# A change to a kernel

A Trainium2 kernel in raw Bass. Each change is traced through the code before it is run; then its result is given, and at the end why.

## The inputs

From the reference program:

~~~python
kernel_name = 'mk_decoder_preln_d2_seqx_r8_7674d2'
~~~

The reference program's inputs, by name, type and shape:

~~~text
x: float32 [16, 64, 256]
ctx_2048: float32 [16, 64, 256]
pos_BxS2: int32 [16, 64]
itok_BxS_4096_4607: int32 [16, 64]
mask_BxS2_ik0: int32 [16, 64]
L0_attn_Wqkv_w: float32 [768, 256]
L0_attn_Wqkv_b: float32 [768]
L0_attn_out_w: float32 [256, 256]
L0_attn_out_b: float32 [256]
L0_xattn_Wq: float32 [256, 256]
L0_xattn_bq: float32 [256]
L0_xattn_Wk: float32 [256, 256]
L0_xattn_bk: float32 [256]
L0_xattn_Wv: float32 [256, 256]
L0_xattn_bv: float32 [256]
L0_xattn_Wo: float32 [256, 256]
L0_xattn_bo: float32 [256]
L0_xattn_ln_gamma: float32 [256]
L0_xattn_ln_beta: float32 [256]
L0_xattn_residual_scale: float32 []
L0_ffn_norm_w: float32 [256]
L0_ffn_gate_w: float32 [32, 256]
L0_ffn_w13: float32 [32, 256, 256]
L0_ffn_w2: float32 [32, 128, 256]
L0_ffn_shared_gate_w: float32 [256, 128]
L0_ffn_shared_up_w: float32 [256, 128]
L0_ffn_shared_down_w: float32 [128, 256]
L1_attn_w_qkv: float32 [768, 256]
L1_attn_w_o: float32 [256, 256]
L1_xattn_Wq: float32 [2048, 256]
L1_xattn_Wk: float32 [512, 256]
L1_xattn_Wv: float32 [512, 256]
L1_xattn_Wo: float32 [256, 2048]
L1_xattn_q_norm_w: float32 [128]
L1_xattn_k_norm_w: float32 [128]
L1_ffn_gate_w: float32 [64, 256]
L1_ffn_gu_w: float32 [64, 128, 256]
L1_ffn_dp_w: float32 [64, 256, 64]
L1_ffn_sh_gate_w: float32 [64, 256]
L1_ffn_sh_up_w: float32 [64, 256]
L1_ffn_sh_down_w: float32 [256, 64]
L1_ffn_sh_gate1_w: float32 [1, 256]
~~~

## The kernel

This version passes the check below. Parts that the changes do not touch are left out, as marked.

~~~python
import numpy as np
import concourse.bass as bass
from concourse import mybir
from contextlib import ExitStack
F32 = mybir.dt.float32
F16 = mybir.dt.float16
BF16 = mybir.dt.bfloat16
I32 = mybir.dt.int32
U32 = mybir.dt.uint32
ALU = mybir.AluOpType
ACT = mybir.ActivationFunctionType
AX = mybir.AxisListType
P = 128
B, S, D = 16, 64, 256
NT = B * S // P
DC = D // P
H = 16
HD = D // H
HG = P // HD
QH = 64 // HD
NP = H // 2
OW = 2 * (HD + 1)
QSCALE = float(HD) ** -0.5
H_UP, W_UP = 32.0, 64.0
PASSES = ((0, 0), (1, 0), (0, 1))
class Store:
# ... lines 27 to 30 left out
    def sb(self, name, shape, dt=F32):
        return self.stack.enter_context(self.nc.sbuf_tensor(name, shape, dt))
# ... lines 33 to 41 left out
    def sems(self, prefix, names):
        return [self.sem(f"{prefix}_{n}") for n in names.split()]
# ... lines 44 to 47 left out
def looped(eng, body, tiles=NT):
    with eng.Fori(0, tiles // 2) as i:
        body(i * 2, 0)
        body(i * 2 + 1, 1)
def skewed(eng, early, mixed, late):
    early(0, 0)
    mixed(0, 0, 1, 1)
    with eng.Fori(0, (NT - 4) // 2) as i:
        mixed(i * 2 + 1, 1, i * 2 + 2, 0)
        mixed(i * 2 + 2, 0, i * 2 + 3, 1)
    mixed(NT - 3, 1, NT - 2, 0)
    mixed(NT - 2, 0, NT - 1, 1)
# ... lines 60 to 74 stand in the diff
        hT = sb(f"{tag}hT", [P, 2, DC, P])
        qT = sb(f"{tag}qT", [P, 2, DC, P])
        KB = sb(f"{tag}KB", [P, DC, QH, P])
        V2 = sb(f"{tag}V2", [P, 2, NP, 2, OW])
        sc = sb(f"{tag}sc", [P, 2, H, S])
        rs = sb(f"{tag}rs", [P, 3, H])
        cn = sb(f"{tag}cn", [P, 2, D])
        cT = sb(f"{tag}cT", [P, 2, DC, P])
# ... lines 83 to 97 stand in the diff
        p_t = ps(f"{tag}pt", [P, 2, 512])
        p_v = ps(f"{tag}pv", [P, 512])
        p_o = ps(f"{tag}po", [P, 512])
        p_qg = p_q[:, 0:D].rearrange("p (g t) -> p g t", g=DC)
        p_kg = p_k[:, 0:D].rearrange("p (g t) -> p g t", g=DC)
        p_h = p_v[:, D:2 * D].rearrange("p (c t) -> p c t", c=DC)
        p_tp = p_t[:, :, :].rearrange("p a (n t) -> p (a n) t", t=P)
        p_sc = p_s[:, :, :].rearrange("p a (h k) -> p (a h) k", k=S)
        p_st = p_s[:, :, :].rearrange("p a (n t) -> p a n t", t=P)
        O = p_o[:, 0:NP * OW].rearrange("p (h d) -> p h d", d=HD + 1)
        (var_ok, rstd_ok, hn_ok, turned, hT_ok, qk_ok, q_out, k_out, v_ok, v_out, s_ok, s_out,
         exp_ok, pt_ok, pt_out, o_ok, o_out, ct_ok, ct_out, proj_ok, zeroed, dve_step, max_ok,
         dvar_ok, drstd_ok, r_step, l_step, res_ok, pool_step, ready, xb_ok) = m.sems(
            tag, "var_ok rstd_ok hn_ok turned hT_ok qk_ok q_out k_out v_ok v_out s_ok s_out"
                 " exp_ok pt_ok pt_out o_ok o_out ct_ok ct_out proj_ok zeroed dve_step max_ok"
                 " dvar_ok drstd_ok r_step l_step res_ok pool_step ready xb_ok")
        block = m.stack.enter_context(nc.Block())
        if ahead:
            block.sync(ahead)
# ... lines 117 to 124 stand in the diff
                col = par * (HD + 1) + HD
                pool.memset(V2[64 * par:64 * par + 64, :, :, :, col:col + 1], 1.0).then_inc(zeroed, 1)
            def root(n):
                u = n % 2
                pool.wait_ge(var_ok, n + 1)
# ... lines 130 to 177 stand in the diff
                act.wait_ge(turned, n + 1)
                act.activation(hT[:, n % 2, :, :], p_h, ACT.Copy).then_inc(hT_ok, 1)
            def q_copy(n):
                u = n % 2
                act.wait_ge(qk_ok, n + 1)
                if causal:
# ... lines 184 to 195 stand in the diff
                    ins = act.activation(sc[:, u, h, :], p_sc[:, h, :], ACT.Exp, bias=nb[:, h:h + 1], scale=QSCALE)
                ins.then_inc(exp_ok, 1)
            def pt_copy(n):
                act.wait_ge(pt_ok, n + 1)
                act.activation(PT[:, n % 2, :, :], p_tp, ACT.Copy).then_inc(pt_out, 1)
# ... lines 201 to 254 stand in the diff
                                  start=True, stop=False, skip_group_check=True)
# ... lines 256 to 262 stand in the diff
                                                KB[rows, g, :, ts], start=not causal, stop=True, skip_group_check=causal)
                        else:
                            for par in range(2):
                                for r in range(2):
                                    rows = slice(64 * r, 64 * r + 64)
                                    ins = pe.matmul(p_st[S * par:S * par + S, r, 2 * g:2 * g + 2, ts],
                                                    qT[rows, u, g, ts], KB[rows, g, par:QH:2, ts], start=True, stop=True)
                ins.then_inc(s_ok, 1)
            def turn_probs(n):
                pe.wait_ge(exp_ok, n + 1)
                for j in range(NP):
# ... lines 274 to 280 stand in the diff
                    pe.wait_ge(res_ok, n)
                E = sc[:, u, :, :].rearrange("p (a c) k -> p a (c k)", c=2)
                for j in range(NP):
                    pr = pair_of(j)
                    for b in range(2):
                        lhs = (E if cross else PT[:, u, :, :])[:, j, S * b:S * b + S]
                        ins = pe.matmul(p_o[S * b:S * b + S, OW * pr:OW * pr + OW], lhs, V2[:, u, pr, b, :], start=True, stop=True)
                ins.then_inc(o_ok, 1)
            def turn_ctx(n):
                pe.wait_ge(o_out, n + 1)
                for c in range(DC):
                    ins = pe.transpose(p_o[:, P * c:P * c + P], cn[:, n % 2, P * c:P * c + P], ident[:, :])
                ins.then_inc(ct_ok, 1)
# ... lines 294 to 335 stand in the diff
                dve.tensor_scalar(mv[:, u, 2:3], mv[:, u, 1:2], 1e-5, None, ALU.add).then_inc(var_ok, 1)
# ... lines 337 to 343 stand in the diff
                    src, mask = bcast(p_kg[:, g, :], 1, QH), bcast(hmask[:, :], 2, P)
# ... lines 345 to 351 stand in the diff
                dve.wait_ge(v_ok, n + 1)
                for b in range(2):
                    for par in range(2):
                        src = p_v[S * b:S * b + S, 0:D].rearrange("p (n a d) -> p n a d", a=2, d=HD)[:, :, par, :]
                        dst_ = V2[64 * par:64 * par + 64, u, :, b, par * (HD + 1):par * (HD + 1) + HD]
# ... lines 357 to 373 stand in the diff
                dve.tensor_reduce(mx[:, :], p_sc, AX.X, ALU.max).then_inc(max_ok, 1)
                dve.wait_ge(max_ok, n + 1)
# ... lines 376 to 444 stand in the diff
    return 16 * len(pairs)
XH, KVH, XD = 16, 4, 128
XSCALE = float(1.0 / np.sqrt(np.float32(XD)))
RH = XD // 2
KEYS = 2 * S
NTAB = B + NT
TWO_PI = 6.283185307179586
PI_A = float(np.frombuffer(np.array([np.float32(TWO_PI).view(np.uint32) & 0xFFFF8000], np.uint32).tobytes(), np.float32)[0])
PI_B = float(np.frombuffer(np.array([np.float32(TWO_PI - PI_A).view(np.uint32) & 0xFFFF8000], np.uint32).tobytes(), np.float32)[0])
PI_C = float(np.float32(TWO_PI - PI_A - PI_B))
ROUND = 12582912.0
PI_MAX = 3.1415925
class Split:
    COLS = DC * (XH + 2 * KVH) * XD
    def __init__(self, g, loaded):
        self.raw = g.sb("xraw", [P, self.COLS])
        self.parts = g.sb("xparts", [P, 2, self.COLS], F16)
        self.loaded, self.high_ok, self.low_ok = loaded, g.sem("xw_high_ok"), g.sem("xw_low_ok")
    def share(self, n):
        return bass.ds(n * (self.COLS // NT), self.COLS // NT)
    def high(self, act, n):
        if type(n) is int and n == 0:
            act.wait_ge(self.loaded, 64)
        act.activation(self.parts[:, 0, self.share(n)], self.raw[:, self.share(n)], ACT.Copy, scale=W_UP)
        act.activation(self.raw[:, self.share(n)], self.raw[:, self.share(n)], ACT.Copy, scale=W_UP).then_inc(self.high_ok, 1)
    def low(self, pool, n):
        pool.wait_ge(self.high_ok, n + 1)
        pool.tensor_tensor(self.parts[:, 1, self.share(n)], self.raw[:, self.share(n)], self.parts[:, 0, self.share(n)],
                           ALU.subtract).then_inc(self.low_ok, 1)
# ... lines 474 to 477 left out
class RopeTables:
    def __init__(self, g, a, room):
# ... lines 480 to 489 left out
        self.loaded, self.step, self.trig, self.made = (g.sem(f"tab_{n}") for n in ("loaded", "step", "trig", "made"))
        self.steps = 0
# ... lines 492 to 496 left out
    def then(self, dve, ins):
        self.steps += 1
        ins.then_inc(self.step, 1)
        dve.wait_ge(self.step, self.steps)
    def angles(self, dve):
        ang, turns = self.ang[:, :, :], self.turns[:, :, :]
        dve.wait_ge(self.loaded, 64)
# ... lines 504 to 537 left out
def attention128(nc, C, w):
    x, ident, neghalf, ctxT = C["x"], C["ident"], C["neghalf"], C["ctxT"]
    tc, ts = C["rope"].tab_c, C["rope"].tab_s
    m = Store(nc)
    NSQ = XH + 2 * KVH
    with m.stack:
        sb, ps = m.sb, m.ps
        wq, wk, wv, wo, loaded = (w[k] for k in ("wq", "wk", "wv", "wo", "loaded"))
        st = sb("xst", [P, 2, 6])
        mv = sb("xmv", [P, 2, 4])
        hn = sb("xhn", [P, 2, D])
# ... lines 549 to 559 left out
        E = sb("xE", [P, XH, KEYS])
        mx = sb("xmx", [P, XH])
        nb = sb("xnb", [P, XH])
        sm = sb("xsm", [P, XH])
        rc = sb("xrc", [P, XH])
        PT = sb("xPT", [P, 2, 4, P])
# ... lines 566 to 569 left out
        p_o = [ps(f"xpo{i}", [P, 512]) for i in range(2)]
        (stat_ok, var_ok, rstd_ok, hn_ok, ctx_ok, r_ok, sq_ok, rope_ok, v_out, add_ok, ms_ok, sr_ok, ss_ok,
         scaled, t_ok, t_out, s_ok, max_ok, nb_ok, exp_ok, rc_ok, e_ok, o_ok, o_out, proj_ok, x_ok, high_ok, chigh_ok) = m.sems(
# ... lines 573 to 586 left out
        def _(pool):
            def root(n, u):
                pool.wait_ge(var_ok, n + 1)
                pool.tensor_tensor(mv[:, u, 3:4], mv[:, u, 2:3], neghalf[:, 0:1], ALU.pow).then_inc(rstd_ok, 1)
            def add(n, k):
                pool.wait_ge(rope_ok, n * 6 + k + 1)
                blk = qr[:, 4 * k:4 * k + 4, :]
                pool.tensor_tensor(blk, blk, t2[:, k % 2, :, :], ALU.add).then_inc(add_ok, 1)
# ... lines 595 to 617 left out
        def _(act):
            def turned(j, dst, src):
                act.wait_ge(t_ok, j + 1)
                act.activation(dst, src, ACT.Copy).then_inc(t_out, 1)
            def own(t):
                return t.rearrange("p c (b k) -> p c b k", b=2)
            def h_out(n, u, j, bank):
                act.wait_ge(t_ok, j + 1)
                act.activation(hs[:, u, 0, :, :], p_t[bank][:, 0:DC, :], ACT.Copy, scale=H_UP)
                act.activation(kv[:, u, 0, :, :, S:KEYS], own(p_t[bank][:, 0:DC, :]), ACT.Copy, scale=H_UP).then_inc(high_ok, 1)
                act.activation(kv[:, u, 0, :, :, 0:S], own(ctxT[:, :, bass.ds(n * P, P)]), ACT.Copy, scale=H_UP).then_inc(chigh_ok, 1)
# ... lines 629 to 637 left out
            def v_copy(n, u, k):
                act.wait_ge(r_ok, n * 8 + k + 1)
                act.activation(V[:, u, (k - 5) // 2, :, :], p_r[k % 2][:, :, :], ACT.Copy, scale=1.0 / (H_UP * W_UP)).then_inc(v_out, 1)
            def exps(n, k):
# ... lines 642 to 646 left out
                ins.then_inc(exp_ok, 1)
            def pt_copy(n, k, j, bank):
                turned(j, PT[:, k % 2, :, :], p_t[bank][:, :, :])
            def o_copy(n, u, k):
                act.wait_ge(o_ok, n * 4 + k + 1)
                act.activation(OT[:, 8 * (k % 2):8 * (k % 2) + 8, k // 2, :],
                               p_o[(u + k) % 2][:, :].rearrange("p (h q) -> p h q", q=S), ACT.Copy).then_inc(o_out, 1)
# ... lines 654 to 715 left out
        def _(pe):
            def turn_h(n, u, j, bank):
                pe.wait_ge(hn_ok, n + 1)
# ... lines 719 to 735 left out
            def scores(n, k):
                b, half = k // 2, k % 2
                pe.wait_ge(exp_ok, n * 4 + max(k - 1, 0))
# ... lines 739 to 749 left out
            def pv(n, u, k, j):
# ... lines 751 to 755 left out
                if k == 0:
                    pe.wait_ge(v_out, n * 2 + 2)
# ... lines 758 to 761 left out
            def project(n, u, quarter):
                if quarter == 0:
                    pe.wait_ge(o_out, n * 4 + 4)
                for h in range(4 * quarter, 4 * quarter + 4):
                    ins = pe.matmul(p_o[u][:, 0:D], OT[:, h, :, :].rearrange("p b q -> p (b q)"), wo[:, h, :],
                                    start=(h == 0), stop=(h == XH - 1))
                if quarter == 3:
                    ins.then_inc(proj_ok, 1)
# ... lines 770 to 775 left out
            pe.wait_ge(loaded, 64)
# ... lines 777 to 851 left out
        def _(dve):
            def tile_of(n):
                return x[:, bass.ds(n, 1), :].rearrange("p a d -> p (a d)")
            def norm_a(n, u):
                dve.bn_stats(st[:, u, :], tile_of(n))
                dve.drain()
                dve.bn_aggr(mv[:, u, 0:2], st[:, u, :]).then_inc(stat_ok, 1)
                dve.wait_ge(stat_ok, n + 1)
                dve.tensor_scalar(mv[:, u, 2:3], mv[:, u, 1:2], 1e-5, None, ALU.add).then_inc(var_ok, 1)
            def norm_b(n, u):
                dve.wait_ge(rstd_ok, n + 1)
                dve.tensor_scalar(hn[:, u, :], tile_of(n), mv[:, u, 0:1], mv[:, u, 3:4], ALU.subtract, ALU.mult).then_inc(hn_ok, 1)
            def low(n, u, bank):
                own = lambda t: t.rearrange("p c (b k) -> p c b k", b=2)
                dve.wait_ge(high_ok, n + 1)
                dve.scalar_tensor_tensor(hs[:, u, 1, :, :], p_t[bank][:, 0:DC, :], H_UP, hs[:, u, 0, :, :], ALU.mult, ALU.subtract)
                dve.scalar_tensor_tensor(kv[:, u, 1, :, :, S:KEYS], own(p_t[bank][:, 0:DC, :]), H_UP, kv[:, u, 0, :, :, S:KEYS],
                                         ALU.mult, ALU.subtract).then_inc(t_out, 1)
                dve.wait_ge(chigh_ok, n + 1)
                dve.scalar_tensor_tensor(kv[:, u, 1, :, :, 0:S], own(ctxT[:, :, bass.ds(n * P, P)]), H_UP, kv[:, u, 0, :, :, 0:S],
                                         ALU.mult, ALU.subtract).then_inc(ctx_ok, 1)
            def rope(n, i):
                k = RING[i]
                src, blk = p_r[k % 2], qr[:, 4 * i:4 * i + 4, :]
# ... lines 876 to 881 left out
                dve.tensor_reduce(ss[:, 4 * i:4 * i + 4], sq[:, i % 2, :, :], AX.X, ALU.add).then_inc(ss_ok, 1)
# ... lines 883 to 887 left out
            def mean_square(n, part):
                dve.wait_ge(ss_ok, n * 6 + (4, 6)[part])
                dve.tensor_scalar(sv[:, RMS[part]], ss[:, RMS[part]], 1.0 / XD, 1e-6 * (H_UP * W_UP) ** 2, ALU.mult, ALU.add).then_inc(ms_ok, 1)
# ... lines 891 to 895 left out
            def maxes(n, k):
                c = slice(4 * k, 4 * k + 4)
                dve.wait_ge(s_ok, n * 4 + k + 1)
                dve.tensor_reduce(mx[:, c], p_s[k % 2][:, :, :], AX.X, ALU.max).then_inc(max_ok, 1)
                dve.wait_ge(max_ok, n * 4 + k + 1)
                dve.tensor_scalar(nb[:, c], mx[:, c], -XSCALE, None, ALU.mult).then_inc(nb_ok, 1)
            def normalise(n, k):
                c = slice(4 * k, 4 * k + 4)
                dve.wait_ge(exp_ok, n * 4 + k + 1)
                dve.reciprocal(rc[:, c], sm[:, c]).then_inc(rc_ok, 1)
                dve.wait_ge(rc_ok, n * 4 + k + 1)
                dve.tensor_tensor(E[:, c, :], E[:, c, :], bcast(rc[:, c], 2, KEYS), ALU.mult).then_inc(e_ok, 1)
            def residual(n, u):
                dve.wait_ge(proj_ok, n + 1)
                dve.tensor_tensor(tile_of(n), tile_of(n), p_o[u][:, 0:D], ALU.add).then_inc(x_ok, 1)
# ... lines 911 to 976 left out
def moe_dense(nc, C, a, out):
# ... lines 978 to 980 left out
    with m.stack:
# ... lines 982 to 996 left out
        with r.stack:
            gate = r.sb("m1gate", [P, DC, E1 + 1])
            st = r.sb("m1st", [P, NT, 6])
            mv = r.sb("m1mv", [P, NT, 2])
            ve = r.sb("m1ve", [P, NT])
            rstd = r.sb("m1rstd", [P, NT])
            hn = r.sb("m1hn", [P, 2, D])
            hT = r.sb("m1hT", [P, 2, DC, P])
# ... lines 1005 to 1021 left out
            with nc.Block() as block:
                @block.sync
                def _(sp):
# ... lines 1025 to 1032 left out
                def _(pool):
# ... lines 1034 to 1039 left out
                def _(act):
# ... lines 1041 to 1063 left out
                def _(pe):
                    def turn(n, u):
                        pe.wait_ge(hn_ok, n + 1)
                        if type(n) is not int or n >= 2:
                            pe.wait_ge(lo_ok, n - 1)
                        for c in range(DC):
                            ins = pe.transpose(p_t[u][:, c, :], hn[:, u, P * c:P * c + P], ident[:, :])
                        ins.then_inc(t_ok, 1)
# ... lines 1072 to 1090 left out
                def _(dve):
# ... lines 1092 to 1106 left out
                    def low(n, u):
                        dve.wait_ge(hi_ok, n + 1)
                        cols = bass.ds(n * P, P)
                        dve.scalar_tensor_tensor(hs[:, 1, :, cols], p_t[u][:, :, :], H_UP, hs[:, 0, :, cols],
                                                 ALU.mult, ALU.subtract).then_inc(lo_ok, 1)
# ... lines 1112 to 1138 left out
        with e.stack:
# ... lines 1140 to 1162 left out
            with nc.Block() as block:
                @block.sync
                def _(sp):
# ... lines 1166 to 1178 left out
                    rows = out.rearrange("(n p) d -> p n d", p=P)
# ... lines 1180 to 1184 left out
                def _(pool):
# ... lines 1186 to 1190 left out
                def _(act):
# ... lines 1192 to 1218 left out
                def _(pe):
# ... lines 1220 to 1258 left out
                def _(dve):
# ... lines 1260 to 1289 left out
SLOTS = E0 * CAP
ST = CAP // P
DROPPED = 2.0 ** 20
NROWS = 3
class SlotRows:
    def __init__(self, g, C, rope):
        self.C, self.rope = C, rope
        self.w4 = g.sb("w4", [P, NT, K0])
        self.slot = g.sb("slot", [P, 2, NT, K0], U32)
        self.rows = g.sb("rows", [P, NROWS, K0, D])
        self.fetched = [g.sem(f"fetched{u}") for u in range(NROWS)]
        self.summed = g.sem("summed")
    def fetch(self, pool, n):
        if n >= NROWS:
            pool.wait_ge(self.summed, K0 * (n - NROWS + 1))
        for k in range(K0):
            pool.indirect_dma_start(self.rows[:, n % NROWS, k, :], None, self.C["slots_out"],
                                    bass.IndirectOffsetOnAxis(ap=self.slot[:, 0, n, k:k + 1], axis=0),
                                    bounds_check=SLOTS - 1, oob_is_err=False).then_inc(self.fetched[n % NROWS], 16)
    def add(self, dve, n):
        xt = self.C["x"][:, n, :]
# ... lines 1311 to 1314 left out
def moe_slots(nc, C, a, rows):
# ... lines 1316 to 1319 left out
    with m.stack:
# ... lines 1321 to 1352 left out
        with r.stack:
# ... lines 1354 to 1357 left out
            before = r.sb("m0before", [P, P])
            ones = r.sb("m0ones", [P, P])
            st = r.sb("m0st", [P, NT, 6])
            mv = r.sb("m0mv", [P, NT, 2])
# ... lines 1362 to 1365 left out
            hn = r.sb("m0hn", [P, NT, D])
            hT = r.sb("m0hT", [P, 2, DC, P])
# ... lines 1368 to 1387 left out
            with nc.Block() as block:
                @block.sync
                def _(sp):
# ... lines 1391 to 1399 left out
                def _(pool):
# ... lines 1401 to 1407 left out
                    pool.tensor_tensor(ws[:, 1, :], rs_[:, :], ws[:, 0, :], ALU.subtract).then_inc(sl_ok, 1)
# ... lines 1409 to 1411 left out
                    pool.wait_ge(C["zero_ok"], 16)
# ... lines 1413 to 1416 left out
                def _(act):
                    def inputs(n, u):
                        act.wait_ge(t_ok, n + 1)
                        act.activation(hT[:, u, :, :], p_t[u][:, :, :], ACT.Copy).then_inc(hT_ok, 1)
# ... lines 1421 to 1424 left out
                    def high(w, raw, done):
                        act.activation(w, raw, ACT.Copy, scale=W_UP)
                        act.activation(raw, raw, ACT.Copy, scale=W_UP).then_inc(done, 1)
# ... lines 1428 to 1444 left out
                def _(pe):
                    def turn(n, u):
                        pe.wait_ge(h2_ok, n + 1)
                        if type(n) is not int or n >= 2:
                            pe.wait_ge(lo_ok, n - 1)
                        for c in range(DC):
                            ins = pe.transpose(p_t[u][:, c, :], h2[:, bass.ds(n, 1), P * c:P * c + P].rearrange("p a d -> p (a d)"), ident[:, :])
                        ins.then_inc(t_ok, 1)
                    def route(n, u):
                        pe.wait_ge(hT_ok, n + 1)
# ... lines 1455 to 1470 left out
                    pe.wait_ge(loaded, 64)
# ... lines 1472 to 1480 left out
                def _(dve):
# ... lines 1482 to 1488 left out
                    dve.tensor_scalar(ve[:, :], mv[:, :, 1], 1e-5, None, ALU.add).then_inc(var_ok, 1)
                    dve.wait_ge(rstd_ok, 1)
                    dve.tensor_tensor(ms[:, :], mv[:, :, 1], rstd[:, :], ALU.mult).then_inc(step, 1)
# ... lines 1492 to 1494 left out
                    dve.tensor_scalar(ms[:, :], ms[:, :], 1e-6, None, ALU.add).then_inc(ms_ok, 1)
                    def norm(n, u):
                        dve.tensor_scalar(hn[:, bass.ds(n, 1), :].rearrange("p a d -> p (a d)"),
                                          x[:, bass.ds(n, 1), :].rearrange("p a d -> p (a d)"),
                                          mv[:, bass.ds(n, 1), 0:1].rearrange("p a b -> p (a b)"), rstd[:, bass.ds(n, 1)],
                                          ALU.subtract, ALU.mult).then_inc(hn_ok, 1)
                        dve.wait_ge(rr_ok, 1)
                        dve.wait_ge(hn_ok, n + 1)
# ... lines 1503 to 1505 left out
                    def low(n, u):
                        dve.wait_ge(hi_ok, n + 1)
                        cols = bass.ds(n * P, P)
                        dve.scalar_tensor_tensor(hs[:, 1, :, cols], p_t[u][:, :, :], H_UP, hs[:, 0, :, cols],
                                                 ALU.mult, ALU.subtract).then_inc(lo_ok, 1)
# ... lines 1511 to 1515 left out
                    def choose(g):
# ... lines 1517 to 1522 left out
                        dve.tensor_tensor(df[:, tiles, :], top[:, tiles, 0:K0], top[:, tiles, 0:1].to_broadcast([P, HT, K0]),
                                          ALU.subtract).then_inc(df_ok, 1)
# ... lines 1525 to 1554 left out
                    dve.wait_ge(loaded, 64)
# ... lines 1556 to 1563 left out
        with e.stack:
# ... lines 1565 to 1593 left out
            with nc.Block() as block:
                @block.sync
                def _(sp):
# ... lines 1597 to 1624 left out
                def _(pool):
# ... lines 1626 to 1637 left out
                def _(act):
# ... lines 1639 to 1670 left out
                def _(pe):
# ... lines 1672 to 1692 left out
                    def turn(k, u):
                        pe.wait_ge(xin[u], (k - u) * 8 + 16)
                        if type(k) is not int or k >= 2:
                            pe.wait_ge(xl_ok, k - 1)
                        for c in range(DC):
                            for s in range(ST):
                                ins = pe.transpose(p_x[u][:, c, P * s:P * s + P], xg[:, u, s, P * c:P * c + P], ident[:, :])
                        ins.then_inc(xt_ok, 1)
# ... lines 1701 to 1736 left out
                def _(dve):
# ... lines 1738 to 1749 left out
                    def x_low(k, u):
                        dve.wait_ge(xh_ok, k + 1)
                        dve.scalar_tensor_tensor(xs[:, u, 1, :, :], p_x[u][:, :, :], H_UP, xs[:, u, 0, :, :],
                                                 ALU.mult, ALU.subtract).then_inc(xl_ok, 1)
# ... lines 1754 to 1757 left out
                    def a_low(k, u):
                        dve.wait_ge(ah_ok, k + 1)
                        dve.tensor_tensor(ap[:, u, 1, :], ac[:, u, :], ap[:, u, 0, :], ALU.subtract).then_inc(al_ok, 1)
                    rope.angles(dve)
                    for q in range(NCH):
# ... lines 1763 to 1768 left out
                        dve.tensor_tensor(sap[:, q, 1, :], sac[:, q, :], sap[:, q, 0, :], ALU.subtract).then_inc(sal_ok, 1)
                    for n in range(NT):
                        dve.wait_ge(sy_ok, n + 1)
                        dve.scalar_tensor_tensor(x[:, n, :], p_y[n % 2][:, 0, :], 1.0 / W_UP, x[:, n, :],
                                                 ALU.mult, ALU.add).then_inc(sx_ok, 1)
# ... lines 1774 to 1789 left out
def decoder(nc, a, out):
    g = Store(nc, last=True)
    with g.stack:
        C = {"x": g.sb("x", [P, NT, D]), "ident": g.sb("ident", [P, P]), "hmask": g.sb("hmask", [P, QH]),
# ... lines 1794 to 1796 left out
        C["slots_in"] = nc.dram_tensor("slots_in", [SLOTS, D], F32, kind="Internal").ap()
        C["slots_out"] = nc.dram_tensor("slots_out", [SLOTS, D], F32, kind="Internal").ap()
        C["zero_ok"] = zero_ok = g.sem("zero_ok")
# ... lines 1800 to 1802 left out
        def weights(g, tag, names, rows):
            w = {k: g.sb(f"{tag}_{k}", [P, DC, D]) for k in ("wq", "wk", "wv", "wo")}
# ... lines 1805 to 1808 left out
            w["loaded"], w["count"] = g.sem(f"{tag}_loaded"), 16 * len(pairs)
            return w, pairs
        w_a1, load_a1 = weights(g, "a1", (), ())
        w_x = {"wo": g.sb("xwo", [P, XH, D]), "loaded": g.sem("x_loaded")}
        split = Split(g, w_x["loaded"])
        load_x = [(w_x["wo"][:, :, :], a["x_wo"])]
        for k, first, heads in (("wq", 0, XH), ("wk", XH, KVH), ("wv", XH + KVH, KVH)):
            w_x[k], dst = split.block(first, heads)
            load_x.append((dst, a[f"x_{k}"]))
        first = Store(nc)
        w_a0, load_a0 = weights(first, "a0", ("bq", "bk"), ("bv", "bo"))
        w_c0, load_c0 = weights(first, "c0", ("bq", "bk"), ("bv", "bo", "gamma", "beta"))
        with nc.Block() as block:
            @block.sync
            def _(sp):
                n = moved(sp, in_sem, [
                    (C["x"][:, :, :], a["x"]), (C["ident"][:, :], a["ident"]), (C["hmask"][:, :], a["hmask"]),
                    (C["cmask"][:, :], a["cmask"]), (mi[:, :], a["mask"]), (C["rs"][:, :], a["rs"].to_broadcast([P, 1]))])
                moved(sp, w_a0["loaded"], load_a0)
                sp.wait_ge(in_sem, n)
            @block.vector
            def _(dve):
                dve.memset(zeros[:, :], 0.0).then_inc(zeroed, 1)
                dve.memset(C["neghalf"][:, :], -0.5)
                dve.wait_ge(in_sem, 16 * 6)
                dve.tensor_scalar(C["hi"][:, :], mi[:, :], 0.5, 100.0 / QSCALE, ALU.is_gt, ALU.mult).then_inc(mask_ok, 1)
                dve.wait_ge(mask_ok, 1)
                dve.tensor_scalar(C["hi"][:, :], C["hi"][:, :], -50.0 / QSCALE, None, ALU.add).then_inc(mask_ok, 1)
                dve.tensor_scalar(C["rs"][:, :], C["rs"][:, :], 0.0, 0.3, ALU.max, ALU.min).then_inc(mask_ok, 1)
                dve.wait_ge(mask_ok, 3)
# ... lines 1839 to 1855 stand in the diff
    import concourse.bacc as bacc
    from concourse.bass_utils import run_bass_kernel_spmd as run
    nc = bacc.Bacc("TRN2", target_bir_lowering=False, num_devices=1)
    v = {k: np.asarray(t) for k, t in inputs.items()}
    def chunked(t):
        return t.reshape(t.shape[0] // P, P, -1).transpose(1, 0, 2)
    def column(t):
        return t.reshape(DC, P).T
    arrays = {
        "x": v["x"].reshape(NT, P, D).transpose(1, 0, 2),
        "ctxT": chunked(v["ctx_2048"].reshape(B * S, D).T),
        "mask": np.concatenate([v["mask_BxS2_ik0"].T] * 2),
        "rs": v["L0_xattn_residual_scale"].reshape(1, 1),
        "ident": np.eye(P, dtype=np.float32),
        "hmask": (np.arange(P)[:, None] % 64 // HD == np.arange(QH)).astype(np.float32),
        "cmask": np.where(np.arange(S) > np.arange(P)[:, None] % S, np.float32(-1e9 / QSCALE), np.float32(0)),
    }
    for tag, qkv, bias, wo, bo in (("a0", "L0_attn_Wqkv_w", "L0_attn_Wqkv_b", "L0_attn_out_w", "L0_attn_out_b"),
                                   ("a1", "L1_attn_w_qkv", None, "L1_attn_w_o", None)):
        for i, n in enumerate("qkv"):
            arrays[f"{tag}_w{n}"] = chunked(v[qkv][D * i:D * i + D].T)
            if bias:
                part = v[bias][D * i:D * i + D]
                arrays[f"{tag}_b{n}"] = part.reshape(1, D) if n == "v" else column(part)
        arrays[f"{tag}_wo"] = chunked(v[wo].T)
# ... lines 1881 to 1919 left out
~~~

## The check

Each version is built for the chip and then run in the instruction-level simulator with its race detector on. The run must end, and the outputs must be finite and agree with the reference within bounds. A version can fail by a data race, a semaphore race, a deadlock, NaN or inf, wrong values, a read of memory that it has not written, or a refusal by the build. The simulator fills memory that was never written with NaN and refuses most reads of bytes that still belong to an earlier tile.

## Change 1, to the kernel above

~~~diff
--- before.py
+++ after.py
@@ -60,15 +60,18 @@
     late(NT - 1, 1)
 def there(n, count=NT):
     return type(n) is not int or 0 <= n < count
-def attention16(nc, C, tag, kind, w, ahead=None, slots=None, split=None):
-    cross, causal, biased = kind == "cross", kind == "causal", kind == "self"
+def attention16(nc, C, tag, segments, ahead=None, slots=None, split=None):
+    TILES = NT * len(segments)
+    CROSS = NT * [k for k, _ in segments].index("cross") if segments[-1][0] == "cross" else TILES
+    causal, biased = segments[0][0] == "causal", segments[0][0] == "self"
     x, ident, hmask, neghalf, ctxT = C["x"], C["ident"], C["hmask"], C["neghalf"], C["ctxT"]
     m = Store(nc)
     with m.stack:
         sb, ps = m.sb, m.ps
-        wq, wk, wv, wo, loaded, nload = (w[k] for k in ("wq", "wk", "wv", "wo", "loaded", "count"))
-        bq, bk = w.get("bq"), w.get("bk")
-        bv, bo, gamma, beta = (w.get(k) for k in ("bv", "bo", "gamma", "beta"))
+        def of(n, name):
+            return segments[n // NT][1][name]
+        def crossed(n):
+            return n >= CROSS
         st = sb(f"{tag}st", [P, 2, 6])
         mv = sb(f"{tag}mv", [P, 2, 4])
         hn = sb(f"{tag}hn", [P, 2, D])
@@ -83,15 +86,14 @@
         if causal:
             ident16 = sb(f"{tag}ident16", [P, P], BF16)
             cmask16 = sb(f"{tag}cmask16", [P, HG, S], BF16)
-        if cross:
+        if CROSS < TILES:
             dl = sb(f"{tag}dl", [P, 2, D])
             rsbo = sb(f"{tag}rsbo", [P, D])
             dst = sb(f"{tag}dst", [P, 6])
             dmv = sb(f"{tag}dmv", [P, 2, 4])
-        else:
-            mx = sb(f"{tag}mx", [P, H])
-            nb = sb(f"{tag}nb", [P, H])
-            PT = sb(f"{tag}PT", [P, 2, NP, P])
+        mx = sb(f"{tag}mx", [P, H])
+        nb = sb(f"{tag}nb", [P, H])
+        PT = sb(f"{tag}PT", [P, 2, NP, P])
         p_q = ps(f"{tag}pq", [P, 512])
         p_k = ps(f"{tag}pk", [P, 512])
         p_s = ps(f"{tag}ps", [P, 2, 512])
@@ -117,8 +119,14 @@
         def pair_of(j):
             r, g, i = j // 4, j // 2 % 2, j % 2
             return 4 * g + 2 * r + i
+        def wait_loaded(eng, n):
+            if n % NT == 0:
+                w = segments[n // NT][1]
+                eng.wait_ge(w["loaded"], w["count"])
         @block.gpsimd
         def _(pool):
+            if slots:
+                slots.fetch(pool, 1)
             pool.memset(V2[:, :, :, :, :], 0.0).then_inc(zeroed, 1)
             pool.wait_ge(zeroed, 1)
             for par in range(2):
@@ -130,48 +138,42 @@
                 pool.tensor_tensor(mv[:, u, 3:4], mv[:, u, 2:3], neghalf[:, 0:1], ALU.pow).then_inc(rstd_ok, 1)
             def shift(n):
                 pool.wait_ge(hn_ok, n + 1)
-                pool.tensor_tensor(x[:, n, :], x[:, n, :], (beta if cross else bo)[:, :], ALU.add).then_inc(xb_ok, 1)
+                pool.tensor_tensor(x[:, n % NT, :], x[:, n % NT, :], of(n, "beta" if crossed(n) else "bo")[:, :], ALU.add).then_inc(xb_ok, 1)
             def droot(n):
-                u = n % 2
-                pool.wait_ge(dvar_ok, n + 1)
+                u, i = n % 2, n - CROSS
+                pool.wait_ge(dvar_ok, i + 1)
                 pool.tensor_tensor(dmv[:, u, 3:4], dmv[:, u, 2:3], neghalf[:, 0:1], ALU.pow).then_inc(drstd_ok, 1)
-                pool.wait_ge(drstd_ok, n + 1)
+                pool.wait_ge(drstd_ok, i + 1)
                 pool.wait_ge(xb_ok, n + 1)
-                xt, d = x[:, n, :], dl[:, u, :]
+                xt, d = x[:, i, :], dl[:, u, :]
                 for k, (dst_, src, other, op) in enumerate((
                         (d, d, dmv[:, u, 0:1].to_broadcast([P, D]), ALU.subtract), (d, d, dmv[:, u, 3:4].to_broadcast([P, D]), ALU.mult),
-                        (d, d, gamma[:, :], ALU.mult), (xt, xt, d, ALU.add))):
+                        (d, d, of(n, "gamma")[:, :], ALU.mult), (xt, xt, d, ALU.add))):
                     pool.tensor_tensor(dst_, src, other, op).then_inc(pool_step, 1)
-                    pool.wait_ge(pool_step, n * 4 + k + 1)
+                    pool.wait_ge(pool_step, i * 4 + k + 1)
             if slots:
                 pool.wait_ge(zeroed, 3)
-                for n in range(1, NROWS):
-                    slots.fetch(pool, n)
                 for n in range(NT):
                     root(n)
-                    if n + NROWS < NT:
-                        slots.fetch(pool, n + NROWS)
+                    if n + 2 < NT:
+                        slots.fetch(pool, n + 2)
                         if n < 4:
                             slots.rope.product(pool, (2, 3, 6, 7)[n])
                 for i in (0, 1, 4, 5):
                     slots.rope.product(pool, i)
-            elif biased:
-                for n in range(NT):
+            else:
+                for n in range(2):
                     root(n)
                     shift(n)
-            else:
-                root(0)
-                root(1)
-                shift(0)
-                shift(1)
-                for n in range(NT):
-                    if n + 2 < NT:
+                for n in range(TILES):
+                    if n + 2 < TILES:
                         root(n + 2)
                         shift(n + 2)
-                    split.low(pool, n)
-                    if n >= 1:
+                    if crossed(n):
+                        split.low(pool, n - CROSS)
+                    if crossed(n - 1):
                         droot(n - 1)
-                droot(NT - 1)
+                droot(TILES - 1)
         @block.scalar
         def _(act):
             def h_out(n):
@@ -184,12 +186,13 @@
                     act.activation(qT[:, u, :, :], p_qg, ACT.Copy).then_inc(q_out, 1)
                 else:
                     for g in range(DC):
-                        ins = act.activation(qT[:, u, g, :], p_qg[:, g, :], ACT.Identity, bias=(bk if cross else bq)[:, g:g + 1])
+                        bias = of(n, "bk" if crossed(n) else "bq")
+                        ins = act.activation(qT[:, u, g, :], p_qg[:, g, :], ACT.Identity, bias=bias[:, g:g + 1])
                     ins.then_inc(q_out, 1)
             def exps(n):
                 u = n % 2
                 act.wait_ge(s_out, n + 1)
-                if cross:
+                if crossed(n):
                     act.activation(sc[:, u, :, :], sc[:, u, :, :], ACT.Exp, scale=QSCALE).then_inc(exp_ok, 1)
                     return
                 for h in range(H):
@@ -201,54 +204,60 @@
             def ct_copy(n):
                 act.wait_ge(ct_ok, n + 1)
                 act.activation(cT[:, n % 2, :, :], p_o[:, 0:D].rearrange("p (c t) -> p c t", c=DC), ACT.Copy).then_inc(ct_out, 1)
-            act.wait_ge(loaded, nload)
+            wait_loaded(act, 0)
             h_out(0)
+            h_out(1)
             q_copy(0)
-            h_out(1)
-            if split:
-                split.high(act, 0)
-            for n in range(NT):
+            for n in range(TILES):
                 exps(n)
-                if n + 1 < NT:
+                if n + 1 < TILES:
+                    wait_loaded(act, n + 1)
                     q_copy(n + 1)
                 if n >= 1:
                     ct_copy(n - 1)
-                if not cross:
+                if not crossed(n):
                     pt_copy(n)
-                if n + 2 < NT:
+                if n + 2 < TILES:
                     h_out(n + 2)
-                if split and n + 1 < NT:
-                    split.high(act, n + 1)
-            ct_copy(NT - 1)
+                if crossed(n):
+                    split.high(act, n - CROSS)
+            ct_copy(TILES - 1)
         @block.tensor
         def _(pe):
             def turn(n):
                 pe.wait_ge(hn_ok, n + 1)
-                if n >= 1:
+                if n == 1:
+                    pe.wait_ge(hT_ok, 1)
+                elif n >= 2:
                     pe.wait_ge(v_out, n)
                 for c in range(DC):
                     ins = pe.transpose(p_h[:, c, :], hn[:, n % 2, P * c:P * c + P], ident[:, :])
                 ins.then_inc(turned, 1)
             def source(n, c):
-                return ctxT[:, c, P * n:P * n + P] if cross else hT[:, n % 2, c, :]
+                return ctxT[:, c, P * (n - CROSS):P * (n - CROSS) + P] if crossed(n) else hT[:, n % 2, c, :]
             def qk(n):
                 pe.wait_ge(hT_ok, n + 1)
-                for out, weight, own in ((p_kg, wq if cross else wk, True), (p_qg, wk if cross else wq, not cross)):
+                cross = crossed(n)
+                for out, weight, own in ((p_kg, of(n, "wq" if cross else "wk"), True), (p_qg, of(n, "wk" if cross else "wq"), not cross)):
                     for g in range(DC):
                         for c in range(DC):
                             src = hT[:, n % 2, c, :] if own else source(n, c)
                             ins = pe.matmul(out[:, g, :], weight[:, c, P * g:P * g + P], src, start=(c == 0), stop=(c == DC - 1))
                 ins.then_inc(qk_ok, 1)
             def values(n):
+                if n == 0:
+                    pe.wait_ge(hT_ok, 2)
+                elif n == 1:
+                    pe.wait_ge(v_out, 1)
                 for c in range(DC):
-                    ins = pe.matmul(p_v[:, 0:D], source(n, c), wv[:, c, :], start=(c == 0), stop=(c == DC - 1))
+                    ins = pe.matmul(p_v[:, 0:D], source(n, c), of(n, "wv")[:, c, :], start=(c == 0), stop=(c == DC - 1))
                 ins.then_inc(v_ok, 1)
             def scores(n):
                 u = n % 2
                 pe.wait_ge(q_out, n + 1)
                 pe.wait_ge(k_out, n + 1)
                 if n >= 1:
-                    pe.wait_ge(s_out if cross else exp_ok, n)
+                    pe.wait_ge(s_out if crossed(n - 1) else exp_ok, n)
                 if causal:
                     for r in range(2):
                         pe.matmul(p_s[:, r, :], ident16[:, :], cmask16[:, :, :].rearrange("p h k -> p (h k)"),
@@ -256,7 +265,7 @@
                 for g in range(DC):
                     for b in range(2):
                         ts = slice(S * b, S * b + S)
-                        if not cross:
+                        if not crossed(n):
                             for r in range(2):
                                 rows = slice(64 * r, 64 * r + 64)
                                 ins = pe.matmul(p_s[S * b:S * b + S, r, 256 * g:256 * g + 256], qT[rows, u, g, ts],
@@ -274,7 +283,7 @@
                     ins = pe.transpose(p_tp[:, j, :], sc[:, n % 2, 2 * j:2 * j + 2, :].rearrange("p a k -> p (a k)"), ident[:, :])
                 ins.then_inc(pt_ok, 1)
             def pv(n):
-                u = n % 2
+                u, cross = n % 2, crossed(n)
                 pe.wait_ge(exp_ok if cross else pt_out, n + 1)
                 pe.wait_ge(v_out, n + 1)
                 if n >= 1:
@@ -294,42 +303,45 @@
             def project(n):
                 pe.wait_ge(ct_out, n + 1)
                 for c in range(DC):
-                    ins = pe.matmul(p_o[:, D:2 * D], cT[:, n % 2, c, :], wo[:, c, :], start=(c == 0), stop=(c == DC - 1))
+                    ins = pe.matmul(p_o[:, D:2 * D], cT[:, n % 2, c, :], of(n, "wo")[:, c, :], start=(c == 0), stop=(c == DC - 1))
                 ins.then_inc(proj_ok, 1)
-            pe.wait_ge(loaded, nload)
+            wait_loaded(pe, 0)
             pe.wait_ge(zeroed, 3)
             if causal:
                 pe.wait_ge(ready, 1)
             turn(0)
+            turn(1)
             qk(0)
             values(0)
-            turn(1)
             scores(0)
-            for n in range(NT):
-                if n + 1 < NT:
+            for n in range(TILES):
+                if n + 1 < TILES:
+                    wait_loaded(pe, n + 1)
                     qk(n + 1)
                 if n >= 1:
                     turn_ctx(n - 1)
-                if n + 1 < NT:
+                if n + 1 < TILES:
                     values(n + 1)
-                if not cross:
+                if not crossed(n):
                     turn_probs(n)
                 if n >= 1:
                     project(n - 1)
-                if n + 1 < NT:
+                if n + 1 < TILES:
                     scores(n + 1)
-                if n + 2 < NT:
+                if n + 2 < TILES:
                     turn(n + 2)
                 pv(n)
-            turn_ctx(NT - 1)
-            project(NT - 1)
+            turn_ctx(TILES - 1)
+            project(TILES - 1)
         @block.vector
         def _(dve):
             def norm_a(n):
                 u = n % 2
                 if slots:
                     slots.add(dve, n)
-                dve.bn_stats(st[:, u, :], x[:, n, :])
+                if n >= NT:
+                    dve.wait_ge(res_ok, n - NT + 1)
+                dve.bn_stats(st[:, u, :], x[:, n % NT, :])
                 dve.drain()
                 dve.bn_aggr(mv[:, u, 0:2], st[:, u, :]).then_inc(dve_step, 1)
                 dve.wait_ge(dve_step, n + 1)
@@ -337,7 +349,7 @@
             def norm_b(n):
                 u = n % 2
                 dve.wait_ge(rstd_ok, n + 1)
-                dve.tensor_scalar(hn[:, u, :], x[:, n, :], mv[:, u, 0:1], mv[:, u, 3:4], ALU.subtract, ALU.mult).then_inc(hn_ok, 1)
+                dve.tensor_scalar(hn[:, u, :], x[:, n % NT, :], mv[:, u, 0:1], mv[:, u, 3:4], ALU.subtract, ALU.mult).then_inc(hn_ok, 1)
             def k_mask(n):
                 dve.wait_ge(qk_ok, n + 1)
                 for g in range(DC):
@@ -345,7 +357,7 @@
                     if causal:
                         ins = dve.tensor_tensor(KB[:, g, :, :], src, mask, ALU.mult)
                     else:
-                        ins = dve.scalar_tensor_tensor(KB[:, g, :, :], src, (bq if cross else bk)[:, g:g + 1], mask, ALU.add, ALU.mult)
+                        ins = dve.scalar_tensor_tensor(KB[:, g, :, :], src, of(n, "bq" if crossed(n) else "bk")[:, g:g + 1], mask, ALU.add, ALU.mult)
                 ins.then_inc(k_out, 1)
             def v_copy(n):
                 u = n % 2
@@ -357,17 +369,17 @@
                         if causal:
                             ins = dve.tensor_copy(dst_, src)
                         else:
-                            bias = bv[S * b:S * b + S, :].rearrange("p (n a d) -> p n a d", a=2, d=HD)[:, :, par, :]
+                            bias = of(n, "bv")[S * b:S * b + S, :].rearrange("p (n a d) -> p n a d", a=2, d=HD)[:, :, par, :]
                             ins = dve.tensor_tensor(dst_, src, bias, ALU.add)
                 ins.then_inc(v_out, 1)
             def soft(n):
                 u = n % 2
                 dve.wait_ge(s_ok, n + 1)
-                if cross:
+                if crossed(n):
                     E = sc[:, u, :, :].rearrange("p (r a c) k -> p r a (c k)", r=2, c=2)
                     for b in range(2):
                         ts = slice(S * b, S * b + S)
-                        ins = dve.tensor_scalar(E[:, :, :, ts], p_st[:, :, :, ts], -50.0 / QSCALE, C["hi"][:, 2 * n + b:2 * n + b + 1],
+                        ins = dve.tensor_scalar(E[:, :, :, ts], p_st[:, :, :, ts], -50.0 / QSCALE, C["hi"][:, 2 * (n - CROSS) + b:2 * (n - CROSS) + b + 1],
                                                 ALU.max, ALU.min)
                     ins.then_inc(s_out, 1)
                     return
@@ -376,69 +388,68 @@
                 dve.tensor_scalar(nb[:, :], mx[:, :], -QSCALE, None, ALU.mult).then_inc(s_out, 1)
             def o_norm(n):
                 u, sums = n % 2, O[:, :, HD]
+                before = n + 2 * max(n - CROSS, 0)
                 dve.wait_ge(o_ok, n + 1)
-                steps = 5 if cross else 1
+                if crossed(n):
+                    dve.tensor_copy(rs[:, 1, :], sums).then_inc(r_step, 1)
+                    dve.wait_ge(r_step, before + 1)
+                    dve.scalar_tensor_tensor(rs[:, 2, :], rs[:, 1, :], 1e-8, rs[:, 1, :], ALU.mult, ALU.add).then_inc(r_step, 1)
+                    dve.wait_ge(r_step, before + 2)
+                    before += 2
+                    sums = rs[:, 2, :]
                 dve.reciprocal(rs[:, 0, :], sums).then_inc(r_step, 1)
-                dve.wait_ge(r_step, n * steps + 1)
-                if cross:
-                    dve.tensor_tensor(rs[:, 1, :], sums, rs[:, 0, :], ALU.mult).then_inc(r_step, 1)
-                    dve.wait_ge(r_step, n * steps + 2)
-                    dve.tensor_scalar(rs[:, 1, :], rs[:, 1, :], 1e-8, None, ALU.add).then_inc(r_step, 1)
-                    dve.wait_ge(r_step, n * steps + 3)
-                    dve.reciprocal(rs[:, 2, :], rs[:, 1, :]).then_inc(r_step, 1)
-                    dve.wait_ge(r_step, n * steps + 4)
-                    dve.tensor_tensor(rs[:, 0, :], rs[:, 0, :], rs[:, 2, :], ALU.mult).then_inc(r_step, 1)
-                    dve.wait_ge(r_step, n * steps + 5)
+                dve.wait_ge(r_step, before + 1)
                 dve.tensor_tensor(cn[:, u, :].rearrange("p (h d) -> p h d", d=HD), O[:, :, 0:HD], bcast(rs[:, 0, :], 2, HD),
                                   ALU.mult).then_inc(o_out, 1)
             def residual(n):
-                u, proj = n % 2, p_o[:, D:2 * D]
+                u, proj, i = n % 2, p_o[:, D:2 * D], n - CROSS
                 dve.wait_ge(proj_ok, n + 1)
-                if cross:
-                    if n >= 2:
-                        dve.wait_ge(pool_step, (n - 1) * 4)
+                if crossed(n):
+                    if i >= 2:
+                        dve.wait_ge(pool_step, (i - 1) * 4)
                     dve.scalar_tensor_tensor(dl[:, u, :], proj, C["rs"][:, 0:1], rsbo[:, :], ALU.mult, ALU.add).then_inc(res_ok, 1)
                     dve.wait_ge(res_ok, n + 1)
                     dve.bn_stats(dst[:, :], dl[:, u, :])
                     dve.drain()
                     dve.bn_aggr(dmv[:, u, 0:2], dst[:, :]).then_inc(l_step, 1)
-                    dve.wait_ge(l_step, n + 1)
+                    dve.wait_ge(l_step, i + 1)
                     dve.tensor_scalar(dmv[:, u, 2:3], dmv[:, u, 1:2], 1e-5, None, ALU.add).then_inc(dvar_ok, 1)
                     return
                 if biased:
                     dve.wait_ge(xb_ok, n + 1)
                 dve.tensor_tensor(x[:, n, :], x[:, n, :], proj, ALU.add).then_inc(res_ok, 1)
-            dve.wait_ge(loaded, nload)
+            wait_loaded(dve, 0)
             dve.wait_ge(zeroed, 3)
             if causal:
                 dve.tensor_copy(ident16[:, :], ident[:, :])
                 dve.tensor_copy(cmask16[:, :, :], bcast(C["cmask"][:, :], 1, HG)).then_inc(ready, 1)
-            if cross:
-                dve.tensor_scalar(rsbo[:, :], bo[:, :], C["rs"][:, 0:1], None, ALU.mult).then_inc(ready, 1)
-                dve.wait_ge(ready, 1)
             norm_a(0)
             norm_b(0)
+            norm_a(1)
+            norm_b(1)
             k_mask(0)
             v_copy(0)
-            norm_a(1)
-            norm_b(1)
             soft(0)
-            for n in range(NT):
+            for n in range(TILES):
                 if n >= 1:
                     o_norm(n - 1)
-                if n + 2 < NT:
+                if n + 2 < TILES:
                     norm_a(n + 2)
-                if n + 1 < NT:
+                if n + 1 < TILES:
+                    wait_loaded(dve, n + 1)
+                    if n + 1 == CROSS:
+                        dve.tensor_scalar(rsbo[:, :], of(n + 1, "bo")[:, :], C["rs"][:, 0:1], None, ALU.mult).then_inc(ready, 1)
+                        dve.wait_ge(ready, 1)
                     k_mask(n + 1)
                     v_copy(n + 1)
-                if n + 2 < NT:
+                if n + 2 < TILES:
                     norm_b(n + 2)
                 if n >= 1:
                     residual(n - 1)
-                if n + 1 < NT:
+                if n + 1 < TILES:
                     soft(n + 1)
-            o_norm(NT - 1)
-            residual(NT - 1)
+            o_norm(TILES - 1)
+            residual(TILES - 1)
 def moved(sp, done, pairs):
     for dst, src in pairs:
         sp.dma_start(dst, src).then_inc(done, 16)
@@ -1839,17 +1850,16 @@
         def ahead(sp):
             sp.dma_start(C["ctxT"][:, :, :], a["ctxT"]).then_inc(w_c0["loaded"], 16)
             moved(sp, w_c0["loaded"], load_c0)
-            w_c0["count"] += 16
             sp.dma_start(C["slots_in"].rearrange("(p a s) d -> p a (s d)", p=P, a=16), bcast(zeros[:, :], 1, 16)).then_inc(zero_ok, 16)
             moved(sp, w_a1["loaded"], load_a1)
             moved(sp, w_x["loaded"], load_x)
+        w_c0["count"] += 16
         with first.stack:
-            attention16(nc, C, "a0", "self", w_a0, ahead=ahead)
-            attention16(nc, C, "c0", "cross", w_c0, split=split)
+            attention16(nc, C, "a0", (("self", w_a0), ("cross", w_c0)), ahead=ahead, split=split)
         rows = SlotRows(g, C, RopeTables(g, a, split.raw))
         C["rope"] = rows.rope
         moe_slots(nc, C, a, rows)
-        attention16(nc, C, "a1", "causal", w_a1, slots=rows)
+        attention16(nc, C, "a1", (("causal", w_a1),), slots=rows)
         attention128(nc, C, w_x)
         moe_dense(nc, C, a, out)
 def kernel(**inputs):
~~~

### Trace

1. The hunks, in order.
   - Signature: `segments`, `TILES`, `CROSS`, `of`, `crossed`. With NT = 16*64/128 = 8, a0 has TILES 16 and CROSS 8; a1 has TILES = CROSS = 8.
   - Buffers: `dl`, `rsbo`, `dst`, `dmv` now live beside `mx`, `nb`, `PT`.
   - `wait_loaded`: waits on a segment's load semaphore when n % 8 == 0.
   - Pool: `fetch(pool, 1)` comes first; the lookahead becomes n+2; `shift`, `droot` and `split.low` run over 16 tiles.
   - ACT: `h_out(1)` before `q_copy(0)`; `split.high` at the iteration end; bias chosen by tile.
   - PE: `turn(1)` before `qk(0)`; new waits in `turn` and `values`; a new choice of wait in `scores`.
   - DVE: `res_ok` wait in `norm_a`; three-step `o_norm`; `i = n - CROSS` in `residual`; `rsbo` built at n+1 == CROSS.
   - Decoder: one call in place of two, `count += 16` moved out of `ahead`.

2. Bank `p_v` holds both `p_h` (columns 256:512) and the values (0:256). Can the new start-up order make PE write while ACT or DVE reads? `turn(1)` waits `hT_ok` 1, so ACT has read turn 0. `values(0)` waits `hT_ok` 2, so ACT has read turn 1. `values(1)` waits `v_out` 1. `turn(2)` waits `v_out` 2. In the middle, `qk(9)` waits `hT_ok` 10 before `values(9)`, and `turn(10)` waits `v_out` 10. At the end, `values(15)` follows `qk(15)`, which waits `hT_ok` 16. Every change of user in the bank is separated by a wait.

3. Does start-up deadlock? DVE does norms 0 and 1, then `k_mask(0)`. Pool does `root(0)`, `shift(0)`, `root(1)`. ACT does `h_out(0)`, `h_out(1)`, `q_copy(0)`. PE `turn(1)` needs `hn_ok` 2 and `hT_ok` 1, both produced ahead of anything that needs `qk_ok`. No cycle.

4. The p_s hand-over at the boundary: `scores(8)` uses `crossed(7)`, false, so it waits `exp_ok` 8, the last ACT read of tile 7. `scores(9)` waits `s_out` 9, the DVE read of tile 8. `soft(8)` writes `sc[:, 0]`, read by `turn_probs(6)`. It waits `s_ok` 9, from scores(8), issued after turn_probs(7), and the Trainium skill's TensorE page says that matmuls complete in program order. This closes.

5. Counts in `o_norm`. Self tiles add 1 each, so r_step is 8 after tile 7. Tile 8: before = 8, waits 9, 10, then before = 10, wait 11. Tile 9: before = 9 + 2 = 11, waits 12, 13, 14. Tile 15: before = 15 + 14 = 29. The counts agree. The operands: `sums` in PSUM is copied to `rs[:, 1, :]`, so the scalar_tensor_tensor has no two PSUM inputs. The value is 1/(s(1 + 1e-8)), the same as the old chain to fp32 rounding.

6. x across segments. `norm_a(8)`, at DVE iteration 6, waits `res_ok` 1; residual(0) ran at iteration 1. `norm_a(15)`, at iteration 13, waits `res_ok` 8; residual(7) ran at iteration 8. Residual of a self tile also waits `xb_ok`, so Pool's bias add precedes it. `shift(8)` writes x[:, 0] after `hn_ok` 9, hence after norm_b's read. x itself is ordered.

7. `droot` counts: `dvar_ok` i+1 and `pool_step` i*4+k+1 start at zero with i = 0 at n = 8. `dl` reuse at i = 2 waits `pool_step` 4, the end of droot(8). 8 is even, so n % 2 and i % 2 agree. `droot(15)` follows the loop. Closed.

8. Who guards the first reads of w_c0? Those bytes are written by DMAs issued in `ahead` with `moved(sp, w_c0["loaded"], load_c0)`, during this same block. The count is now raised before the call, so `wait_loaded` at n = 8 asks for all of them, ctxT included.
   - PE: `wait_loaded(pe, 8)` at iteration 7, before `qk(8)`, the first read of wq, wk or ctxT. Covered.
   - ACT: `wait_loaded(act, 8)` before `q_copy(8)`. Covered.
   - DVE: `wait_loaded(dve, 8)` at iteration 7, before `rsbo` and `k_mask(8)`. Covered.
   - Pool: it has no `wait_loaded`. It reads `beta` in `shift` and `gamma` in `droot`, so it relies on DVE's wait.

9. Is Pool's first `beta` read behind DVE's wait? At Pool iteration 6, `root(n + 2)`, `shift(n + 2)` give `shift(8)`. Its only wait is `pool.wait_ge(hn_ok, n + 1)`, that is 9, and it then reads `of(n, "beta" if crossed(n) else "bo")[:, :]`, w_c0's beta. The ninth `hn_ok` is from `norm_b(8)`, which DVE issues under `if n + 2 < TILES` in iteration 6. DVE's wait on w_c0 is in iteration 7, at `wait_loaded(dve, n + 1)` with n + 1 = 8. So the increment precedes the load wait.

10. Could another chain carry the load's completion to Pool? `norm_b(8)` depends on `rstd_ok` 9 (Pool's own root), and on DVE work through `v_copy(7)`. That reaches PE's `values(7)` and `qk(7)` and ACT's `q_copy(7)`. All are at iteration 6, before PE's and ACT's `wait_loaded` of tile 8. `ahead` only issues and never waits. `split.high(0)`, with its wait on w_x, comes at ACT iteration 8. The first block's printed waits are on `in_sem`, and the c0 loads are issued after it. Queue position would not help either: the Trainium skill's DMA page says that only the full completion count shows that data has landed. Thus the DMA write of beta and the Pool read in shift(8) have no ordering between them. Formerly c0 was its own call, and DVE's `wait_ge(loaded, nload)` stood before its norm_b(0), hence before any shift.

11. Is the rest of Pool's reading covered? `shift(9)` waits `hn_ok` 10, from norm_b(9) in iteration 7 after DVE's wait. `droot(8)` waits `dvar_ok` 1, later still, so gamma is covered. Only the tile 8 read of beta is exposed.

12. Fetches in a1: rows 1, then 2 to 7 at n = 0 to 5. `fetch(3)` at n = 1 waits `summed` K0, from add(0), and `root(1)` has already seen var_ok 2. The slot table predates the block. How row 0 is fetched is in left-out lines; the diff leaves that alone. `split.low(0)` at Pool iteration 8 needs `high_ok` 1 from ACT iteration 8, and ACT needs nothing later from Pool there.

13. Weighing: banks, counts, deadlock and arithmetic close. The one fault is `shift(8)` reading `beta` with no wait on w_c0's load. In time the DMA may well land long before tile 8, so values could come out right, but the ordering is missing on every schedule and a race detector judges that. The forecast is a data race in SBUF between the beta load and the Pool add.

Verdict before the run: it fails with a data race (chance of passing: 8 in 100).

### Result

The version failed with a data race.

~~~text
RaceCondition: Single-core race (core 0)
READ(c0_beta) without proper synchronization with prior op WRITE(c0_beta) that updates c0_loaded to 176, but this READ only waited on c0_loaded >= 0. The prior op is SDMA packets on HWDGE queue of SP (qSPDynamicHW) engines 0,1,2,3,4,5,6,7,8,9,10,11,12,13,14,15 (#24 on engine 0).
Prior Instruction I-103 :  SP DMACopy out=[dt.float32@c0_beta_set:[[256, 128], [1, 256]]] in=[dt.float32@in_c0_beta_set:[[0, 128], [1, 256]]] queue=qSPDynamicHW mode=Copy oob_is_err=True cce_op=AluOpType.bypass single_packet=False ant_dge_precooked=True  update:S[c0_loaded]+=16
Current Instruction I-154 :  PL TensorTensor wait:S[a0_hn_ok]>=9 out=[dt.float32@x_set:[[2048, 128], [1, 256]]] in=[dt.float32@x_set:[[2048, 128], [1, 256]], dt.float32@c0_beta_set:[[256, 128], [1, 256]]] op=AluOpType.add  update:S[a0_xb_ok]++1
~~~

## Trying a fix

Step 9 found this fault: I-154 is the Pool add of `shift(8)`, released by `a0_hn_ok` >= 9, while I-103 writes `c0_beta` and raises `c0_loaded` to 176, of which Pool waited for 0. Pool needs its own load wait; one in `shift` also precedes `droot`'s gamma read.

~~~diff
--- before.py
+++ after.py
@@ -138,4 +138,5 @@
                 pool.tensor_tensor(mv[:, u, 3:4], mv[:, u, 2:3], neghalf[:, 0:1], ALU.pow).then_inc(rstd_ok, 1)
             def shift(n):
+                wait_loaded(pool, n)
                 pool.wait_ge(hn_ok, n + 1)
                 pool.tensor_tensor(x[:, n % NT, :], x[:, n % NT, :], of(n, "beta" if crossed(n) else "bo")[:, :], ALU.add).then_inc(xb_ok, 1)
~~~

At tile 8 Pool now waits for `c0_loaded` >= 176, which is ten listed loads plus `ctxT`, each adding 16, so beta and gamma have both landed. `ahead` issues without waiting, so the wait adds no cycle; at tile 0 it repeats the a0 load wait. a1 never calls `shift`. The remaining risk is a second fault, in the merged call or in a later block, that this race hid. Chance of passing: 86 in 100.

The patched version passed the check.

The run confirms that the load wait inside `shift` closes the race and that no second fault showed in the simulator; the patched version was not run on a chip. The patch cures the fault. It gives up the chance for Pool to start tile 8's bias add, or `root(9)` behind it, before all of c0's loads have landed. At tile 0 the wait adds nothing: `hn_ok` 1 already follows DVE's `wait_loaded(dve, 0)`. A wait of Pool's own is not the only cure, as the text before the patch has it: DVE's load wait placed before `norm_b(8)` would reach Pool through `hn_ok` 9; that was not run.

## Why change 1 failed

The rule that decides the case is in the Trainium skill's DMA page: only the full completion count shows that a load's data has landed. An increment that DVE issues before its own wait on that count cannot pass it on to Pool. Before the change, c0 was a separate call, and DVE's `dve.wait_ge(loaded, nload)` stood ahead of its first `norm_b`, so each `hn_ok` that Pool waited for carried the load with it.

On a chip the read is equally unguarded and could take stale beta if the loads ran late; likely they land in time, but that was not run.

The trace in hindsight. Steps 8 to 10 decided it, and the run bore out their conclusion. Two remarks in step 10 are false, though neither changes that conclusion. The work behind `v_copy(7)` does not reach ACT's `q_copy(7)`: `values(7)` comes before `scores(7)`, which is what waits for `q_out` 8, and on ACT `qk(7)` needs only `h_out(7)`, at iteration 5, through `hT_ok` 8. The first block also prints waits on `mask_ok`, not only on `in_sem`, but these come from DVE's own work and carry no c0 load. Step 1 is wrong on one count: Pool's loop and `shift` run over 16 tiles, but `droot` and `split.low` are called for tiles 8 to 15 only. The r_step counts recompute to 8 after tile 7, 11 after tile 8 and 32 after tile 15, as the waits require. Step 12 rested on left-out lines for row 0, and step 10 on the printed waits only. The run of the patched version also raised no complaint about the banks, `o_norm`, `norm_a` or `droot`, which closes those doubts for the simulator. The trace named no second fault, and none appeared.

To carry over. When two calls are merged so that one stage runs ahead across the old boundary, check for each engine that its first read of the second segment's loaded weights follows a wait on that load, either its own or one that another engine makes before the increment that releases the read, since another engine's wait may come an iteration later.
